# A change to a kernel

A Trainium2 kernel in raw Bass. Each change is traced through the code before it is run; then its result is given, and at the end why.

## The inputs

The reference program's inputs, by name, type and shape:

~~~text
x: float32 [32, 32, 512]
ctx_768: float32 [32, 257, 384]
mask_BxS2_bf1: bool [32, 257]
L0_xattn_Wq: float32 [512, 512]
L0_xattn_Wk: float32 [384, 512]
L0_xattn_Wv: float32 [384, 512]
L0_xattn_Wo: float32 [512, 512]
L0_attn_Wq: float32 [512, 512]
L0_attn_Wk: float32 [512, 512]
L0_attn_Wv: float32 [512, 512]
L0_attn_Wo: float32 [512, 512]
L0_attn_bo: float32 [512]
L0_ffn_n1_w: float32 [512]
L0_ffn_qkv_w: float32 [1536, 512]
L0_ffn_o_w: float32 [512, 512]
L0_ffn_n2_w: float32 [512]
L0_ffn_gate_w: float32 [8, 512]
L0_ffn_up_w: float32 [2048, 512]
L0_ffn_down_w: float32 [512, 2048]
~~~

## The kernel

This version passes the check below. Parts that the changes do not touch are left out, as marked.

~~~python
from contextlib import ExitStack
import concourse.bass as bass
from concourse import mybir
F32 = mybir.dt.float32
F32R = mybir.dt.float32r
U8 = mybir.dt.uint8
ALU = mybir.AluOpType
ACT = mybir.ActivationFunctionType
AX = mybir.AxisListType
P = 128
D = 512
KC = D // P
CC = 3
HD = 32
SEQ = 32
NB = 32
KEYS = 257
MAIN = KEYS - 1
PAIRS = NB // 2
TILES = NB * SEQ // P
HALVES = 2
HT = TILES // HALVES
HALF = HT * P
# ... lines 24 to 31 left out
CREDIT = 1
# ... lines 33 to 39 left out
USE_UP = (36, 44)
USES = 52 // 2
FREES = 36 // 2
class Chain:
    def __init__(self, eng, sem):
        self.eng, self.sem, self.base, self.n = eng, sem, 0, 0
    def step(self, ins):
        ins.then_inc(self.sem, 1)
        self.n += 1
# ... lines 49 to 51 left out
        self.before, self.per = self.base + self.n, per
# ... lines 53 to 59 left out
def stand_alone(eng, passed):
    eng.sem_inc(passed, 1)
def product(pe, out, left, right, first, last):
    pe.matmul(out, left[0], right[0], start=first, stop=False)
    pe.matmul(out, left[0], right[1], start=False, stop=False)
    return pe.matmul(out, left[1], right[0], start=False, stop=last)
class Shared:
    def __init__(self, nc, stack):
        self.raw = stack.enter_context(nc.sbuf_tensor("raw", [P, KC, D], F32))
        self.heads_raw = stack.enter_context(nc.sbuf_tensor("heads_raw", [P, KC, HALF], F32R))
# ... lines 70 to 75 stand in the diff
        self.gate_step = stack.enter_context(nc.semaphore("gate_step"))
        self.causal_step = stack.enter_context(nc.semaphore("causal_step"))
        self.unit_in = [stack.enter_context(nc.semaphore(f"unit_in{i}")) for i in range(2)]
        self.heads_in = stack.enter_context(nc.semaphore("c_heads_in"))
def load_heads(sp, shared, heads_dram, h):
    sp.dma_start(shared.heads_raw[:].bitcast(F32).rearrange("p t d -> p (t d)").rearrange("p (q n) -> p q n", q=HPAIRS),
                 heads_dram.rearrange("(h q) p n -> h p q n", h=HALVES)[bass.ds(h, 1)]
                 .rearrange("o p q n -> (o p) q n")).then_inc(shared.heads_in, 16)
def build(nc, x, ctx_main, ctx_last, mask, wq, wk, wv, units, gate, n1, n2, bo, out):
    heads_dram = nc.dram_tensor("heads_scratch", (PAIRS, P, 256), F32, kind="Internal").ap()
    vlast_dram = nc.dram_tensor("vlast_scratch", (NB, 4, P), F32, kind="Internal").ap()
    with ExitStack() as stack:
        banks = {}
        for name in ("proj0", "proj1", "tr0", "tr1", "s0", "s1", "o0", "o1"):
            banks[name] = stack.enter_context(nc.psum_tensor(name, [P, 512], F32))
        ident = stack.enter_context(nc.sbuf_tensor("ident", [P, P], F32))
        shared = Shared(nc, stack)
# ... lines 93 to 95 left out
def cross_attention(nc, banks, ident, shared, x, ctx_main, ctx_last, mask, wq, wk, wv,
# ... lines 97 to 99 left out
    with ExitStack() as stack:
        def sb(name, shape, dt=F32):
            return stack.enter_context(nc.sbuf_tensor(name, shape, dt))
        def sem(name):
            return stack.enter_context(nc.semaphore(name))
        def split_pair(name, shape):
            return sb(name + "_hi", shape, F32R), sb(name + "_lo", shape, F32R)
        proj = [banks["proj0"], banks["proj1"]]
        tr = [banks["tr0"], banks["tr1"]]
        score_bank = [banks["s0"], banks["s1"], *tr]
        out_bank = [banks["o0"], banks["o1"]]
        wv_raw, wq_raw = sb("wv_raw", [P, CC, D]), shared.raw
        wk_s, wv_s, wq_s = split_pair("wk", [P, CC, D]), split_pair("wv", [P, CC, D]), split_pair("wq", [P, KC, D])
# ... lines 113 to 118 left out
        ctx_s = [split_pair(f"ctx{i}", [P, CC, 512]) for i in range(2)]
# ... lines 120 to 123 left out
        probs = sb("probs", [P, 2, KC, KEYS])
        v_last = probs[0:NB, 0, :, 0:P]
        probs_t = sb("probs_t", [P, 2, 2, KC, P])
        x_raw = sb("x_raw", [P, D])
# ... lines 128 to 134 stand in the diff
        rstd = sb("rstd", [P, 1])
        minus_half = sb("minus_half", [P, 1])
# ... lines 137 to 143 left out
        passed_pool, passed_dve, passed_sp = sem("passed_pool"), sem("passed_dve"), sem("passed_sp")
# ... lines 145 to 159 left out
        k_done = [sem(f"k_done{i}") for i in range(2)]
        v_full = [sem(f"v_full{i}") for i in range(2)]
        v_done = [sem(f"v_done{i}") for i in range(2)]
        s_full, s_read = sem("s_full"), sem("s_read")
        bias_ready, exp_done = sem("bias_ready"), sem("exp_done")
        pt_full = [sem(f"pt_full{i}") for i in range(2)]
        pt_done = [sem(f"pt_done{i}") for i in range(2)]
# ... lines 167 to 170 left out
        def _(sp):
# ... lines 172 to 203 left out
            sp.dma_start(shared.gate_raw[:], gate).then_inc(shared.const_in, 16)
            for row, vector in zip(shared.rows, (n1, n2, bo)):
                sp.dma_start(row[:], vector.unsqueeze(0).to_broadcast([P, D])).then_inc(shared.const_in, 16)
            sp.wait_ge(w_lo, 4)
            for v in range(2):
                sp.dma_start(shared.raw[:, 2 * v:2 * v + 2, :], units[0, :, 2 * v:2 * v + 2, :]
                             ).then_inc(shared.unit_in[v], 16)
# ... lines 211 to 223 left out
            for par in range(2):
                sp.wait_ge(heads_out[par], 16 * TILES // HALVES + CREDIT)
# ... lines 226 to 229 left out
        def _(pool):
            chain = Chain(pool, pool_step)
            pool.sem_inc(v_full[1], CREDIT)
            def split_ctx(t, par):
                q = 2 * t + par
                wait(pool, s_read, 8 * q - 8 + KC)
# ... lines 236 to 239 left out
                wait(pool, v_full[1], 2 * q - 2 + CREDIT)
# ... lines 241 to 262 left out
            pool.memset(q_diag[:], 0.0).then_inc(diag_zero, 1)
            for part in gate_s:
                pool.memset(part[:].bitcast(F32), 0.0).then_inc(gate_step, 1)
            pool.memset(shared.causal[:], 0.0).then_inc(shared.causal_step, 1)
            pool.wait_ge(shared.causal_step, 1)
            for b in range(4):
                rows = slice(32 * b, 32 * b + 32)
                pool.affine_select(out=shared.causal[rows, :], in_=shared.causal[rows, :], compare_op=ALU.is_ge,
                                   fill=-BIG, base=0, pattern=[[-1, SEQ]], channel_multiplier=1
                                   ).then_inc(shared.causal_step, 1)
                pool.wait_ge(shared.causal_step, b + 2)
# ... lines 274 to 282 left out
        def _(act):
            def copy_k(t, par, j):
                q = 2 * t + par
                act.wait_ge(k_full[0], 2 * q + j + 1)
                act.activation(k_t[par][:, 2 * j, :, 0:MAIN],
                               proj[0][:].rearrange("p (b n) -> p b n", b=2), ACT.Copy).then_inc(k_done[0], 1)
            def copy_v(t, par, j):
                q = 2 * t + par
                act.wait_ge(v_full[0], 2 * q + j + 1)
                act.activation(v_sb[par][:, j, 0, :], proj[0][:], ACT.Copy).then_inc(v_done[0], 1)
            def exps(t, par, b):
# ... lines 294 to 299 left out
                last.then_inc(exp_done, 1)
            def copy_pt(t, par, b):
                q = 2 * t + par
                act.wait_ge(pt_full[0], 2 * q + b + 1)
                act.activation(probs_t[:, b, 0].rearrange("p g n -> p (g n)"), tr[0][:], ACT.Copy
                               ).then_inc(pt_done[0], 1)
            def copy_xt(t):
                act.wait_ge(xt_full, t + 1)
                act.activation(x_t[0][:].rearrange("p c n -> p (c n)"), tr[0][:], ACT.Copy).then_inc(xt_hi, 1)
# ... lines 309 to 315 left out
            for n, (raw, parts) in enumerate(((wk_raw, wk_s), (wv_raw, wv_s), (wq_raw, wq_s))):
                act.wait_ge(w_in[n], 16)
                act.activation(parts[0][:], raw[:], ACT.Copy).then_inc(w_hi, 1)
# ... lines 319 to 332 left out
            act.wait_ge(shared.const_in, 64)
            act.wait_ge(gate_step, 2)
            act.activation(gate_s[0][:, :, 0:NE], shared.gate_raw[:], ACT.Copy).then_inc(gate_step, 1)
# ... lines 336 to 362 left out
        def _(dve):
            chain = Chain(dve, dve_step)
            def copy_k(t, par, j):
                q = 2 * t + par
                dve.wait_ge(k_full[1], 2 * q + j + 1)
                dve.tensor_copy(k_t[par][:, 2 * j + 1, :, 0:MAIN],
                                proj[1][:].rearrange("p (b n) -> p b n", b=2)).then_inc(k_done[1], 1)
# ... lines 370 to 373 left out
            def copy_v(t, par, j):
                q = 2 * t + par
                dve.wait_ge(v_full[1], 2 * q + j + 1 + CREDIT)
                dve.tensor_copy(v_sb[par][:, j, 1, :], proj[1][:]).then_inc(v_done[1], 1)
            def mask_max(t, par):
                q = 2 * t + par
                dve.wait_ge(mask_ready, q + 1)
                for b in range(2):
                    for g in range(KC):
                        dve.wait_ge(s_full, 8 * q + 4 * b + g + 1)
                        stand_alone(dve, passed_dve)
                        dve.tensor_tensor_reduce(
                            out=probs[:, b, g, :], in0=score_bank[g][:, 0:KEYS], in1=mask_bias[par][:, b, :],
                            scale=1.0, scalar=-3.0e38, op0=ALU.add, op1=ALU.max,
                            accum_out=row_max[:, b, g:g + 1]).then_inc(s_read, 1)
                    dve.wait_ge(s_read, 8 * q + 4 * b + 4 + KC)
                    dve.tensor_scalar(exp_bias[:, b, :], row_max[:, b, :], -SCALE, None, ALU.mult
                                      ).then_inc(bias_ready, 1)
            def copy_pt(t, par, b):
                q = 2 * t + par
                dve.wait_ge(pt_full[1], 2 * q + b + 1)
                dve.tensor_copy(probs_t[:, b, 1].rearrange("p g n -> p (g n)"), tr[1][:]).then_inc(pt_done[1], 1)
# ... lines 396 to 410 left out
            def copy_q_rows(t):
                dve.wait_ge(q_full, t + 1)
                dve.tensor_copy(q_sb[:], tr[1][:]).then_inc(q_copied, 1)
# ... lines 414 to 420 left out
            def finish_heads(t, par):
                q = 2 * t + par
                dve.wait_ge(exp_done, 2 * q + 2)
# ... lines 424 to 444 left out
            dve.sem_inc(s_read, KC)
# ... lines 446 to 507 left out
        def _(pe):
            def keys(t, par, j, on=(0, 1)):
                q = 2 * t + par
                pe.wait_ge(ctx_ready, q + 1)
                if True:
                    for bank in on:
                        g = 2 * j + bank
                        if j == 0:
                            wait(pe, v_done[bank], 2 * q)
                        else:
                            pe.wait_ge(k_done[bank], 2 * q + 1)
                        for c in range(CC):
# ... lines 520 to 538 stand in the diff
                    pe.wait_ge(k_done[bank], 2 * q + 2)
                pe.wait_ge(k_last_ready, q + 1)
                pe.wait_ge(q_diag_ready, 2 * t + 2)
                for b in range(2):
                    for g in range(KC):
                        pe.wait_ge(s_read, 8 * q + 4 * b + g + 1)
                        pe.matmul(score_bank[g][:, 0:KEYS], q_diag[:, 4 * g + 2 * par + b, :],
                                  k_t[par][:, g, b, 0:KEYS], start=True, stop=True).then_inc(s_full, 1)
            def transpose_x(t):
                pe.wait_ge(x_hat_ready, t + 1)
                if not isinstance(t, int):
                    pe.wait_ge(s_read, 16 * t + KC - 1)
# ... lines 551 to 553 left out
            def queries(t):
                pe.wait_ge(xt_lo, t + 1)
                if not isinstance(t, int):
                    pe.wait_ge(s_read, 16 * t + KC)
                for c in range(KC):
                    last = product(pe, tr[1][:], [s[:, c, :] for s in x_t], [w[:, c, :] for w in wq_s],
                                   c == 0, c == KC - 1)
                last.then_inc(q_full, 1)
            def transpose_q(t):
                pe.wait_ge(q_copied, t + 1)
# ... lines 564 to 579 stand in the diff
                    pe.wait_ge(v_done[bank], 2 * q + 2)
                pe.wait_ge(pv_read, q + CREDIT)
                for b in range(2):
                    for c in range(2):
                        pe.wait_ge(pt_done[c], 2 * q + b + 1 + CREDIT)
                    for g in range(KC):
                        for c in range(2):
                            last = pe.matmul(out_bank[b][:, g * P:(g + 1) * P], probs_t[:, b, c, g, :],
# ... lines 588 to 599 left out
            for c in range(CC):
                last = product(pe, proj[1][:], [s[:, c, :] for s in last_s], [w[:, c, :] for w in wv_s],
                               c == 0, c == CC - 1)
# ... lines 603 to 606 left out
            keys(0, 0, 0)
            pe.wait_ge(w_lo, 4)
# ... lines 609 to 623 stand in the diff
                keys(t + 1, 0, 0, (0,))
                transpose_x(t + 1)
                keys(t + 1, 0, 0, (1,))
                queries(t + 1)
                keys(t + 1, 0, 1, (0,))
# ... lines 629 to 641 stand in the diff
    out_halves = out.rearrange("(h t p) d -> h p t d", h=HALVES, p=P)
    with ExitStack() as stack:
        def sb(name, shape, dt=F32):
            return stack.enter_context(nc.sbuf_tensor(name, shape, dt))
        def sem(name):
            return stack.enter_context(nc.semaphore(name))
        def split_pair(name, shape):
            return sb(name + "_hi", shape, F32R), sb(name + "_lo", shape, F32R)
        proj = [banks["proj0"], banks["proj1"]]
        tr = [banks["tr0"], banks["tr1"]]
        score_bank = [banks["s0"], banks["s1"]]
        out_bank = [banks["o0"], banks["o1"]]
        down_bank = score_bank + out_bank
        gate_bank, gate_t_bank = score_bank
        unit_raw = [shared.raw[:, 2 * i:2 * i + 2, :] for i in range(2)]
        unit_s = [split_pair(f"unit{i}", [P, KC, D]) for i in range(RING)]
        res = sb("res", [P, HT, D])
        y = sb("y", [P, HT, D])
        heads_s = split_pair("heads_s", [P, KC, HALF])
# ... lines 661 to 667 stand in the diff
        pt_diag = [sb(f"pt_diag{i}", [P, 16, P]) for i in range(2)]
        pr_t = sb("pr_t", [P, 16, SEQ])
        act_buf = [sb(f"act_buf{i}", [P, HALF]) for i in range(2)]
        h_s = split_pair("h_s", [P, 8, HALF])
        gate_s, causal = shared.gate_s, shared.causal
        logits = sb("logits", [NE, HALF])
        n1_all, n2_all, bo_all = shared.rows
# ... lines 675 to 678 left out
        root_in = sb("root_in", [P, 2, HT])
        rstd = sb("c_rstd", [P, 2, HT])
# ... lines 681 to 683 left out
        top = sb("top", [P, HT, NE])
        g_small = sb("g_small", [P, 5, HT])
# ... lines 686 to 692 stand in the diff
        pool_step, dve_step = sem("c_pool_step"), sem("c_dve_step")
        p_full = [sem(f"p_full{i}") for i in range(2)]
        p_free = [sem(f"p_free{i}") for i in range(2)]
# ... lines 696 to 702 stand in the diff
        pt_low, pt_high = sem("pt_low"), sem("pt_high")
        var_ready, rstd_ready = sem("c_var_ready"), sem("c_rstd_ready")
# ... lines 705 to 713 left out
        def unit_used(u, h):
# ... lines 715 to 718 left out
                return proj_full(last_use[u], h)
            if u in (11, 15):
# ... lines 721 to 726 stand in the diff
            def load_unit(h, u):
                for v in range(2):
                    wait(sp, unit_ready, 2 * (NU * h + u) + v - 1)
                    sp.dma_start(unit_raw[v], units[u, :, 2 * v:2 * v + 2, :]).then_inc(unit_in[v], 16)
            def half(h):
# ... lines 732 to 744 left out
            with sp.Fori(0, HALVES - 1) as h:
# ... lines 746 to 748 left out
                for par in range(2):
                    sp.wait_ge(shared.heads_out[par], 16 * TILES + CREDIT)
# ... lines 751 to 758 left out
            sp.wait_ge(stored, 16 * HT * HALVES + CREDIT)
        @block.gpsimd
        def _(pool):
            chain = Chain(pool, pool_step)
            def low_unit(h, u, vs=(0, 1)):
                hi, lo = unit_s[u % RING]
                for v in vs:
                    pool.wait_ge(unit_hi, 2 * (NU * h + u) + v + 1)
                    stand_alone(pool, passed_pool)
# ... lines 768 to 773 stand in the diff
                chain.step(pool.tensor_scalar(root_in[:, 0, t:t + 1], mean_var[:, t, 1:2], LN_EPS, None, ALU.add))
                chain.wait()
                pool.tensor_tensor(rstd[:, 0, t:t + 1], root_in[:, 0, t:t + 1], minus_half[:], ALU.pow
                                   ).then_inc(rstd_ready, 1)
            def root_square(h, stage, t):
                pool.wait_ge(square_ready, 8 * h + 4 * (stage - 1) + t + 1 + CREDIT)
                stand_alone(pool, passed_pool)
                chain.step(pool.tensor_scalar(root_in[:, 1, t:t + 1], square_sum[:, t:t + 1], 1.0 / D, RMS_EPS,
                                              ALU.mult, ALU.add))
                chain.wait()
# ... lines 784 to 791 stand in the diff
                chain.base = chain.before + per * h
                low_unit(h, 0)
                low_unit(h, 1, (0,))
                root_var(h, 0, 0)
                low_unit(h, 1, (1,))
                root_var(h, 0, 1)
                root_var(h, 0, 2)
# ... lines 799 to 806 stand in the diff
                root_var(h, 1, 2)
                root_square(h, 1, 1)
# ... lines 809 to 816 stand in the diff
                    low_unit(h, u)
            chain.leave(HALVES)
        @block.scalar
        def _(act):
            def high_unit(h, u, vs=(0, 1)):
                if vs[0] == 0:
                    act.wait_ge(*unit_used(u - RING, h))
                for v in vs:
                    act.wait_ge(unit_in[v], 16 * (NU * h + u + 1))
                    act.activation(unit_s[u % RING][0][:, 2 * v:2 * v + 2, :], unit_raw[v], ACT.Copy
                                   ).then_inc(unit_hi, 1)
            def high_xt(h, stage, t):
                n = 4 * stage + t
                act.wait_ge(t_full[n % 2], 6 * h + n // 2 + 1)
                act.activation(xt_s[0][:, :, t * P:(t + 1) * P],
                               tr[n % 2][:].rearrange("p (c n) -> p c n", c=KC), ACT.Copy).then_inc(t_hi, 1)
            def copy_v(h, layer, t):
                n = USE_V[layer] + t
                act.wait_ge(*proj_full(n, h))
                act.activation(v_tok[:, t, :], proj[n % 2][:], ACT.Copy).then_inc(p_free[n % 2], 1)
# ... lines 837 to 843 left out
            def copy_q(h, layer, m):
                act.wait_ge(*proj_full(USE_KQ[layer] + 2 * m + 1, h))
                act.activation(q_t[m % 2][:], proj[1][:], ACT.Copy).then_inc(p_free[1], 1)
# ... lines 847 to 855 left out
            def high_heads(h, layer, m):
                n = 4 * layer + m
                act.wait_ge(at_full[n % 2], 4 * h + n // 2 + 1)
                act.activation(heads_s[0][:, m, :], out_bank[n % 2][:], ACT.Copy).then_inc(heads_hi, 1)
            def square(h, stage, t):
# ... lines 861 to 864 left out
                act.wait_ge(square_ready, 8 * h + 4 * (stage - 1) + t + CREDIT)
                act.activation(act_buf[0][:], y[:, t, :], ACT.Square, accum_out=square_sum[:, t:t + 1]
                               ).then_inc(square_ready, 1)
            def attention(h, layer):
                ahead = (5, 9)[layer]
                for m in range(KC):
# ... lines 871 to 876 left out
                    if m == 3:
                        high_unit(h, ahead, (1,))
                    if m >= 2:
                        high_heads(h, layer, m - 2)
                    if m >= 1:
# ... lines 882 to 891 stand in the diff
                act.activation(heads_s[0][:].rearrange("p g (n i) -> p g n i", i=SEQ),
                               heads_raw.rearrange("p (n g i) -> p g n i", g=4, i=SEQ),
                               ACT.Copy).then_inc(heads_hi, 1)
                high_unit(h, 1)
                high_xt(h, 0, 0)
                high_xt(h, 0, 1)
# ... lines 898 to 910 stand in the diff
                square(h, 1, 2)
# ... lines 912 to 916 left out
                high_unit(h, 7)
# ... lines 918 to 932 left out
                act.activation(logits[:], gate_bank[0:NE, :], ACT.Copy).then_inc(logits_ready, 1)
# ... lines 934 to 956 left out
        def _(dve):
            chain = Chain(dve, dve_step)
            def low_xt(h, stage, t):
                n = 4 * stage + t
                at = slice(t * P, (t + 1) * P)
                dve.wait_ge(t_hi, 12 * h + n + 1)
                dve.tensor_tensor(xt_s[1][:, :, at], tr[n % 2][:].rearrange("p (c n) -> p c n", c=KC),
                                  xt_s[0][:, :, at].bitcast(F32), ALU.subtract).then_inc(t_free[n % 2], 1)
            def low_raw_heads(h, t):
                dve.wait_ge(heads_hi, 9 * h + 1)
                at = slice(t * P, (t + 1) * P)
                dve.tensor_tensor(heads_s[1][:, :, at].rearrange("p g (n i) -> p g n i", i=SEQ),
                                  heads_raw.rearrange("p (n g i) -> p g n i", g=4, i=SEQ)[:, :, 4 * t:4 * t + 4],
                                  heads_s[0][:, :, at].rearrange("p g (n i) -> p g n i", i=SEQ).bitcast(F32),
                                  ALU.subtract).then_inc(heads_lo, 1)
            def low_heads(h, layer, m):
                n = 4 * layer + m
                dve.wait_ge(heads_hi, 9 * h + 1 + n + 1)
                dve.tensor_tensor(heads_s[1][:, m, :], out_bank[n % 2][:], heads_s[0][:, m, :].bitcast(F32),
                                  ALU.subtract).then_inc(heads_lo, 1)
            def add_res(h, stage, t):
# ... lines 978 to 982 left out
                dve.tensor_tensor(row, proj[n % 2][:], row, ALU.add).then_inc(p_free[n % 2], 1)
# ... lines 984 to 989 left out
            def x_hat_free(h, stage, t):
                if t >= 2:
                    dve.wait_ge(t_full[t % 2], 6 * h + (4 * stage + t) // 2)
            def layer_norm(h, stage, t):
                dve.wait_ge(rstd_ready, 8 * h + 4 * stage + t + 1)
                if stage == 0:
                    x_hat_free(h, 0, t)
                    dve.tensor_scalar(x_hat[t % 2][:], res[:, t, :], mean_var[:, t, 0:1], rstd[:, 0, t:t + 1],
                                      ALU.subtract, ALU.mult).then_inc(x_hat_ready, 1)
                else:
                    dve.tensor_scalar(y[:, t, :], res[:, t, :], mean_var[:, t, 0:1], rstd[:, 0, t:t + 1],
                                      ALU.subtract, ALU.mult).then_inc(y_ready, 1)
            def rms_norm(h, stage, t):
                dve.wait_ge(rms_ready, 8 * h + 4 * (stage - 1) + t + 1)
# ... lines 1004 to 1007 left out
            def softmax(h, layer, m):
                n = 4 * layer + m
                bank = score_bank[n % 2][:].rearrange("p (n j) -> p n j", j=SEQ)
                dve.wait_ge(sc_full[n % 2], 4 * h + n // 2 + 1)
                if layer == 1:
                    chain.step(dve.tensor_tensor(masked[:], bank, causal[:].unsqueeze(1).to_broadcast([P, 16, SEQ]), ALU.add))
                    chain.wait()
                    bank = masked[:]
# ... lines 1016 to 1019 left out
            def softmax_end(h, layer, m):
# ... lines 1021 to 1029 left out
                chain.step(dve.tensor_tensor(pr[:], pr[:], r_den[:].unsqueeze(2).to_broadcast([P, 16, SEQ]), ALU.mult))
# ... lines 1031 to 1034 left out
                for b in (2, 3):
                    rows = slice(32 * b, 32 * b + 32)
# ... lines 1037 to 1051 stand in the diff
                stand_alone(dve, passed_dve)
                for t in range(HT):
                    chain.step(dve.max(top[:, t, :], gate_t_bank[:, t * NE:(t + 1) * NE]))
                chain.wait()
                chain.step(dve.tensor_copy(g_small[:, 0, :], top[:, :, 0]))
                chain.wait()
                dve.tensor_tensor(top[:], top[:], g_small[:, 0, :].unsqueeze(2).to_broadcast([P, HT, NE]),
                                  ALU.subtract).then_inc(top_ready, 1)
# ... lines 1060 to 1079 left out
            def low_h(h, f, j):
                k = 8 * f + j
                dve.wait_ge(h_hi, 16 * h + k + 1)
                dve.scalar_tensor_tensor(h_s[1][:, j, :], act_buf[j % 2][:], 0.5, h_s[0][:, j, :].bitcast(F32),
                                         ALU.mult, ALU.subtract).then_inc(h_lo, 1)
            def add_down(h, f, t):
                dve.wait_ge(down_full, 8 * h + 4 * f + t + 1 + CREDIT)
# ... lines 1087 to 1093 stand in the diff
                chain.base = chain.before + per * h
                low_raw_heads(h, 0)
# ... lines 1096 to 1114 left out
                dve.wait_ge(stored, 16 * HT * h + CREDIT)
# ... lines 1116 to 1143 left out
                for f in range(2):
# ... lines 1145 to 1152 left out
                    for t in range(HT):
                        add_down(h, f, t)
                        if f == 1:
                            dve.wait_ge(down_read, 8 * h + 4 * f + t + 1 + CREDIT)
                            dve.tensor_tensor(y[:, t, :], y[:, t, :], res[:, t, :], ALU.add).then_inc(final, 1)
            chain.leave(HALVES)
        @block.tensor
        def _(pe):
            def project(h, stage, t, cs=range(KC)):
                n = USE_WO[stage] + t
                u = (0, 4, 8)[stage]
# ... lines 1164 to 1177 stand in the diff
                    last.then_inc(p_full[n % 2], 1)
            def transpose_x(h, stage, t):
                n = 4 * stage + t
                pe.wait_ge(x_hat_ready, 12 * h + n + 1)
                pe.wait_ge(t_free[n % 2], 6 * h + n // 2 + CREDIT)
                for c in range(KC):
                    last = pe.transpose(tr[n % 2][:, c * P:(c + 1) * P], x_hat[n % 2][:, c * P:(c + 1) * P], ident[:])
                last.then_inc(t_full[n % 2], 1)
            def values(h, layer, t):
                n = USE_V[layer] + t
                u = (1, 5)[layer]
                if t == 0:
                    pe.wait_ge(unit_ready, 2 * NU * h + 2 * u + 2)
                pe.wait_ge(t_free[t % 2], 6 * h + (4 * layer + t) // 2 + 1 + CREDIT)
                pe.wait_ge(*proj_free(n, h))
                for c in range(KC):
                    last = product(pe, proj[n % 2][:], [s[:, c, t * P:(t + 1) * P] for s in xt_s],
                                   [s[:, c, :] for s in unit_s[u % RING]], c == 0, c == KC - 1)
                last.then_inc(p_full[n % 2], 1)
            def features(h, u, n, m, half=None):
                if m == 0:
                    pe.wait_ge(unit_ready, 2 * NU * h + 2 * u + 2)
                k = n - USE_UP[0]
                if k < 2:
                    pe.wait_ge(*proj_free(n, h))
                else:
                    pe.wait_ge(silu_ready, 16 * h + k - 1 + CREDIT)
                at = slice(0, HALF) if half is None else slice(half * HALF // 2, (half + 1) * HALF // 2)
                for c in range(KC):
                    last = product(pe, proj[n % 2][:, at], [s[:, c, m * P:(m + 1) * P] for s in unit_s[u % RING]],
                                   [s[:, c, at] for s in xt_s], c == 0, c == KC - 1)
                if half != 0:
                    last.then_inc(p_full[n % 2], 1)
# ... lines 1211 to 1214 left out
            def scores(h, layer, m):
# ... lines 1216 to 1223 left out
                for t in range(HT):
                    for b in range(4):
                        rows = slice(32 * b, 32 * b + 32)
                        last = pe.matmul(score_bank[n % 2][rows, t * P:(t + 1) * P],
                                         q_t[m % 2][:, t * P + 32 * b:t * P + 32 * b + 32],
                                         k_diag[m % 2][:, 4 * t + b, :], start=True, stop=True)
                last.then_inc(sc_full[n % 2], 1)
            def attend(h, layer, m):
                n = 4 * layer + m
                pe.wait_ge(pt_low, 8 * h + n + 1 + CREDIT)
                pe.wait_ge(pt_high, 8 * h + n + 1)
# ... lines 1235 to 1241 stand in the diff
                        last = pe.matmul(out_bank[n % 2][rows, t * P:(t + 1) * P],
                                         v_tok[:, t, m * P + 32 * a:m * P + 32 * a + 32],
                                         pt_diag[m % 2][:, 4 * t + a, :], start=True, stop=True)
                last.then_inc(at_full[n % 2], 1)
            def attention(h, layer):
# ... lines 1247 to 1259 left out
                    project(h, layer + 1, 1, (c,))
                attend(h, layer, 3)
# ... lines 1262 to 1269 stand in the diff
                                   c == 0, c == KC - 1)
                last.then_inc(gate_full, 1)
            def gate_transpose(h):
                pe.wait_ge(logits_ready, h + 1)
                stand_alone(pe, passed_pe)
                for t in range(HT):
# ... lines 1276 to 1278 left out
            def down(h, f):
                for d in range(2):
# ... lines 1281 to 1283 left out
                    for t in range(HT):
                        if d == 0 and f == 0:
# ... lines 1286 to 1292 stand in the diff
                            last = product(pe, down_bank[t][:], [s[:, 4 * d + c, t * P:(t + 1) * P] for s in h_s],
                                           [s[:, c, :] for s in unit_s[u % RING]],
# ... lines 1295 to 1297 left out
                        elif t == HT - 1:
# ... lines 1299 to 1301 left out
            with pe.Fori(0, HALVES) as h:
# ... lines 1303 to 1331 left out
                pe.wait_ge(t_free[1], 6 * h + 5 + CREDIT)
# ... lines 1333 to 1340 stand in the diff
                    for j in range(2 if f == 0 else 0, 8):
                        features(h, (9, 13)[f] + j // 4, USE_UP[f] + j, j % 4)
# ... lines 1343 to 1381 left out
~~~

## The check

Each version is built for the chip and then run in the instruction-level simulator with its race detector on. The run must end, and the outputs must be finite and agree with the reference within bounds. A version can fail by a data race, a semaphore race, a deadlock, NaN or inf, wrong values, a read of memory that it has not written, or a refusal by the build. The simulator fills memory that was never written with NaN and refuses most reads of bytes that still belong to an earlier tile. The race detector takes semaphore waits and drains, with what follows from them, as order. Queue order serves between TensorE's matmuls and transposes, except in the row-tile case below; on another engine it does not order a compute instruction's write after an earlier compute instruction's read, whatever the distance. It also counts as data races, when nothing orders them, two engines on one PSUM bank and 32-partition quadrant, reads included; two matmuls from different row tiles of one tiling mode into one bank and quadrant; and two Pool instructions in which different Q7 cores both read or both write the same 16 partitions, the cores being counted from each operand's start partition. A wait on an engine's compute instruction covers its earlier compute instructions. Most reads of SBUF or PSUM bytes last written under another tensor's name are refused, padding included.

## Change 1, to the kernel above

~~~diff
--- before.py
+++ after.py
@@ -70,6 +70,7 @@
         self.gate_raw = stack.enter_context(nc.sbuf_tensor("gate_raw", [P, KC, NE], F32))
         self.gate_s = [stack.enter_context(nc.sbuf_tensor(f"gate_{part}", [P, KC, P], F32R)) for part in ("hi", "lo")]
         self.rows = [stack.enter_context(nc.sbuf_tensor(name, [P, D], F32)) for name in ("n1_all", "n2_all", "bo_all")]
+        self.diag = stack.enter_context(nc.sbuf_tensor("diag", [P, 16, P], F32))
         self.causal = stack.enter_context(nc.sbuf_tensor("causal", [P, SEQ], F32))
         self.heads_out = [stack.enter_context(nc.semaphore(f"heads_out{i}")) for i in range(2)]
         self.const_in = stack.enter_context(nc.semaphore("const_in"))
@@ -128,7 +129,7 @@
         x_hat = sb("x_hat", [P, D])
         x_t = split_pair("x_t", [P, KC, P])
         q_sb = sb("q_sb", [P, D])
-        q_diag = sb("q_diag", [P, 4 * 4, P])
+        q_diag = shared.diag
         stats = sb("stats", [P, 6])
         mean_var = sb("mean_var", [P, 2])
         var_eps = sb("var_eps", [P, 1])
@@ -520,19 +521,18 @@
                             last = product(pe, proj[bank][:], [w[:, c, g * P:(g + 1) * P] for w in wk_s],
                                            [s[:, c, :] for s in ctx_s[par]], c == 0, c == CC - 1)
                         last.then_inc(k_full[bank], 1)
-            def values(t, par, bs=(0, 1)):
-                q = 2 * t + par
-                for b in bs:
-                    for bank in range(2):
-                        if b == 0:
-                            pe.wait_ge(k_done[bank], 2 * q + 2)
-                        else:
-                            pe.wait_ge(v_done[bank], 2 * q + 1)
-                        at = slice(MAIN * b + P * bank, MAIN * b + P * bank + P)
-                        for c in range(CC):
-                            last = product(pe, proj[bank][:], [s[:, c, at] for s in ctx_s[par]],
-                                           [w[:, c, :] for w in wv_s], c == 0, c == CC - 1)
-                        last.then_inc(v_full[bank], 1)
+            def values(t, par, b, on=(0, 1)):
+                q = 2 * t + par
+                for bank in on:
+                    if b == 0:
+                        pe.wait_ge(k_done[bank], 2 * q + 2)
+                    else:
+                        pe.wait_ge(v_done[bank], 2 * q + 1)
+                    at = slice(MAIN * b + P * bank, MAIN * b + P * bank + P)
+                    for c in range(CC):
+                        last = product(pe, proj[bank][:], [s[:, c, at] for s in ctx_s[par]],
+                                       [w[:, c, :] for w in wv_s], c == 0, c == CC - 1)
+                    last.then_inc(v_full[bank], 1)
             def scores(t, par):
                 q = 2 * t + par
                 for bank in range(2):
@@ -564,16 +564,16 @@
                 for g in range(KC):
                     last = pe.transpose(tr[0][:, g * P:(g + 1) * P], q_sb[:, g * P:(g + 1) * P], ident[:])
                 last.then_inc(qt_full, 1)
-            def transpose_probs(t, par):
-                q = 2 * t + par
-                pe.wait_ge(s_read, 8 * q + 8 + KC)
-                for b in range(2):
-                    pe.wait_ge(exp_done, 2 * q + b + 1)
-                    for c in range(2):
-                        pe.wait_ge(pt_done[c], 2 * q + b + CREDIT)
-                        for g in range(KC):
-                            last = pe.transpose(tr[c][:, g * P:(g + 1) * P], probs[:, b, g, c * P:(c + 1) * P], ident[:])
-                        last.then_inc(pt_full[c], 1)
+            def transpose_probs(t, par, b):
+                q = 2 * t + par
+                if b == 0:
+                    pe.wait_ge(s_read, 8 * q + 8 + KC)
+                pe.wait_ge(exp_done, 2 * q + b + 1)
+                for c in range(2):
+                    pe.wait_ge(pt_done[c], 2 * q + b + CREDIT)
+                    for g in range(KC):
+                        last = pe.transpose(tr[c][:, g * P:(g + 1) * P], probs[:, b, g, c * P:(c + 1) * P], ident[:])
+                    last.then_inc(pt_full[c], 1)
             def attend(t, par):
                 q = 2 * t + par
                 for bank in range(2):
@@ -609,15 +609,18 @@
             queries(0)
             keys(0, 0, 1)
             transpose_q(0)
-            values(0, 0)
+            values(0, 0, 0)
+            values(0, 0, 1)
             def even_pair(t):
                 scores(t, 0)
                 keys(t, 1, 0)
                 keys(t, 1, 1)
-                transpose_probs(t, 0)
-                values(t, 1, (0,))
+                transpose_probs(t, 0, 0)
+                values(t, 1, 0, (0,))
+                transpose_probs(t, 0, 1)
+                values(t, 1, 0, (1,))
                 attend(t, 0)
-                values(t, 1, (1,))
+                values(t, 1, 1)
             with pe.Fori(0, TILES - 1) as t:
                 even_pair(t)
                 scores(t, 1)
@@ -629,13 +632,16 @@
                 transpose_q(t + 1)
                 keys(t + 1, 0, 1, (1,))
                 pe.wait_ge(q_diag_ready, 2 * t + 4)
-                transpose_probs(t, 1)
-                values(t + 1, 0, (0,))
+                transpose_probs(t, 1, 0)
+                values(t + 1, 0, 0, (0,))
+                transpose_probs(t, 1, 1)
+                values(t + 1, 0, 0, (1,))
                 attend(t, 1)
-                values(t + 1, 0, (1,))
+                values(t + 1, 0, 1)
             even_pair(TILES - 1)
             scores(TILES - 1, 1)
-            transpose_probs(TILES - 1, 1)
+            for b in range(2):
+                transpose_probs(TILES - 1, 1, b)
             attend(TILES - 1, 1)
 def rest_of_layer(nc, banks, ident, shared, x, heads_dram, units, out):
     x_halves = x.rearrange("(h t p) d -> h p t d", h=HALVES, p=P)
@@ -661,7 +667,7 @@
         xt_s = sb("xt_s_hi", [P, KC, HALF], F32R), shared.heads_raw
         x_hat = [sb(f"c_x_hat{i}", [P, D]) for i in range(2)]
         q_t = [sb(f"q_t{i}", [P, HALF]) for i in range(2)]
-        k_diag = [sb(f"k_diag{i}", [P, 16, P]) for i in range(2)]
+        k_diag = [shared.diag, sb("k_diag1", [P, 16, P])]
         v_tok = sb("v_tok", [P, HT, D])
         masked = sb("masked", [P, 16, SEQ])
         pr = sb("pr", [P, 16, SEQ])
@@ -686,7 +692,7 @@
         weight = sb("weight", [P, HT])
         passed_pool, passed_dve, passed_pe = sem("c_passed_pool"), sem("c_passed_dve"), sem("c_passed_pe")
         passed_sp = sem("c_passed_sp")
-        kdiag_ready, ptdiag_ready = sem("kdiag_ready"), sem("ptdiag_ready")
+        diag_ready = sem("diag_ready")
         unit_in, heads_in = shared.unit_in, shared.heads_in
         unit_hi, unit_ready, down_half = sem("unit_hi"), sem("unit_ready"), sem("down_half")
         x_in = [sem(f"c_x_in{i}") for i in range(HT)]
@@ -696,7 +702,8 @@
         t_full = [sem(f"t_full{i}") for i in range(2)]
         t_hi, x_hat_ready = sem("t_hi"), sem("c_x_hat_ready")
         t_free = [sem(f"t_free{i}") for i in range(2)]
-        heads_hi, heads_lo = sem("heads_hi"), sem("heads_lo")
+        heads_hi, heads_whole = sem("heads_hi"), sem("heads_whole")
+        heads_lo, heads_lo_pool = sem("heads_lo"), sem("heads_lo_pool")
         sc_full = [sem(f"sc_full{i}") for i in range(2)]
         at_full = [sem(f"at_full{i}") for i in range(2)]
         shifted, exp_ready, transposed = sem("shifted"), sem("exp_ready"), sem("transposed")
@@ -721,6 +728,12 @@
                 return down_half, 2 * h + (1 if u == 11 else 2) + CREDIT
             return down_full, 8 * h + (4 if u == 12 else 8) + CREDIT
         heads_raw = shared.heads_raw[:].bitcast(F32).rearrange("p t d -> p (t d)")
+        def low_part(h, layer, m):
+            if m == 2:
+                return heads_lo_pool, 2 * h + layer + 1
+            return heads_lo, 10 * h + HT + 3 * layer + (m + 1 if m < 2 else 3)
+        def bank_read(h, n):
+            return (heads_whole, 2 * h + n // 4 + 1) if n % 4 == 2 else low_part(h, n // 4, n % 4)
         block = stack.enter_context(nc.Block())
         @block.sync
         def _(sp):
@@ -768,6 +781,11 @@
                     at = slice(2 * v, 2 * v + 2)
                     pool.tensor_tensor(lo[:, at, :], unit_raw[v], hi[:, at, :].bitcast(F32), ALU.subtract
                                        ).then_inc(unit_ready, 1)
+            def low_heads(h, layer):
+                pool.wait_ge(heads_whole, 2 * h + layer + 1)
+                stand_alone(pool, passed_pool)
+                pool.tensor_tensor(heads_s[1][:, 2, :], act_buf[1][:], heads_s[0][:, 2, :].bitcast(F32),
+                                   ALU.subtract).then_inc(heads_lo_pool, 1)
             def root_var(h, stage, t):
                 pool.wait_ge(var_ready, 8 * h + 4 * stage + t + 1)
                 stand_alone(pool, passed_pool)
@@ -784,8 +802,7 @@
                 pool.tensor_tensor(rstd[:, 1, t:t + 1], root_in[:, 1, t:t + 1], minus_half[:], ALU.pow
                                    ).then_inc(rms_ready, 1)
             chain.step(pool.memset(minus_half[:], -0.5))
-            for i in range(2):
-                pool.memset(k_diag[i][:], 0.0).then_inc(kdiag_ready, 1)
+            pool.memset(k_diag[1][:], 0.0).then_inc(diag_ready, 1)
             per = 16
             chain.enter(0, per)
             with pool.Fori(0, HALVES) as h:
@@ -799,8 +816,10 @@
                 low_unit(h, 2, (0,))
                 root_var(h, 0, 3)
                 low_unit(h, 2, (1,))
-                for u in range(3, 7):
+                for u in range(3, 6):
                     low_unit(h, u)
+                low_heads(h, 0)
+                low_unit(h, 6)
                 root_var(h, 1, 0)
                 root_var(h, 1, 1)
                 root_square(h, 1, 0)
@@ -809,8 +828,10 @@
                 root_square(h, 1, 2)
                 root_var(h, 1, 3)
                 root_square(h, 1, 3)
-                for u in range(7, 11):
+                for u in range(7, 10):
                     low_unit(h, u)
+                low_heads(h, 1)
+                low_unit(h, 10)
                 for t in range(HT):
                     root_square(h, 2, t)
                 for u in range(11, NU):
@@ -882,10 +903,11 @@
                         copy_pt(h, layer, m - 1)
                 exp(h, layer, 3)
                 high_heads(h, layer, 2)
-                high_unit(h, ahead + 1)
+                act.activation(act_buf[1][:], out_bank[0][:], ACT.Copy).then_inc(heads_whole, 1)
                 copy_pt(h, layer, 3)
+                high_unit(h, ahead + 1, (0,))
                 high_heads(h, layer, 3)
-            act.wait_ge(ptdiag_ready, 2)
+                high_unit(h, ahead + 1, (1,))
             with act.Fori(0, HALVES) as h:
                 high_unit(h, 0)
                 act.wait_ge(heads_in, 16 * h + 16)
@@ -898,13 +920,13 @@
                 high_unit(h, 2)
                 copy_v(h, 0, 0)
                 high_xt(h, 0, 2)
-                high_unit(h, 3)
                 copy_v(h, 0, 1)
                 high_xt(h, 0, 3)
+                high_unit(h, 3)
                 copy_v(h, 0, 2)
                 copy_v(h, 0, 3)
                 high_unit(h, 4)
-                act.wait_ge(kdiag_ready, 2)
+                act.wait_ge(diag_ready, 3)
                 attention(h, 0)
                 square(h, 1, 0)
                 square(h, 1, 1)
@@ -1037,15 +1059,16 @@
                     last = dve.tensor_copy(pt_diag[m % 2][rows, :, rows], pr_t[rows])
                 last.then_inc(pt_high, 1)
             def attention(h, layer):
+                if layer == 0:
+                    for t in range(HT):
+                        chain.step(dve.tensor_tensor(res[:, t, :], res[:, t, :], bo_all[:], ALU.add))
                 for m in range(KC):
                     softmax(h, layer, m)
                     if m == 3:
-                        low_heads(h, layer, 2)
+                        low_heads(h, layer, 1)
                     softmax_end(h, layer, m)
-                    if layer == 0:
-                        chain.step(dve.tensor_tensor(res[:, m, :], res[:, m, :], bo_all[:], ALU.add))
-                    if m in (1, 2):
-                        low_heads(h, layer, m - 1)
+                    if m == 1:
+                        low_heads(h, layer, 0)
                 low_heads(h, layer, 3)
             def gate_top(h):
                 dve.wait_ge(gate_t_full, h + 1)
@@ -1087,7 +1110,7 @@
                 dve.scalar_tensor_tensor(y[:, t, :], down_bank[t][:], weight[:, t:t + 1], y[:, t, :],
                                          ALU.mult, ALU.add).then_inc(down_read, 1)
             for i in range(2):
-                dve.memset(pt_diag[i][:], 0.0).then_inc(ptdiag_ready, 1)
+                dve.memset(pt_diag[i][:], 0.0).then_inc(diag_ready, 1)
             per = 63
             chain.enter(0, per)
             with dve.Fori(0, HALVES) as h:
@@ -1164,14 +1187,14 @@
                 if stage == 0:
                     if t == 0:
                         pe.wait_ge(silu_ready, 16 * h + CREDIT)
-                    pe.wait_ge(heads_lo, 12 * h + t + 1)
+                    pe.wait_ge(heads_lo, 10 * h + t + 1)
                 if cs[0] == 0:
                     pe.wait_ge(*proj_free(n, h))
                 for c in cs:
                     if t == 0 and c % 2 == 0:
                         pe.wait_ge(unit_ready, 2 * (NU * h + u) + c // 2 + 1)
                     if t == 0 and stage:
-                        pe.wait_ge(heads_lo, 12 * h + HT + 4 * (stage - 1) + c + 1)
+                        pe.wait_ge(*low_part(h, stage - 1, c))
                     last = product(pe, proj[n % 2][:], [s[:, c, t * P:(t + 1) * P] for s in heads_s],
                                    [s[:, c, :] for s in unit_s[u % RING]], c == 0, c == KC - 1)
                 if c == KC - 1:
@@ -1235,7 +1258,7 @@
                 if n < 2:
                     pe.wait_ge(down_read, 8 * h + CREDIT)
                 else:
-                    pe.wait_ge(heads_lo, 12 * h + HT + n - 1)
+                    pe.wait_ge(*bank_read(h, n - 2))
                 for t in range(HT):
                     for a in range(4):
                         rows = slice(32 * a, 32 * a + 32)
@@ -1262,8 +1285,6 @@
                 project(h, layer + 1, 0, (3,))
                 project(h, layer + 1, 1, (3,))
             def gate_logits(h):
-                for bank in range(2):
-                    pe.wait_ge(t_free[bank], 6 * h + 6 + CREDIT)
                 pe.wait_ge(shifted, 8 * h + 8)
                 for c in range(KC):
                     last = product(pe, gate_bank[:], [s[:, c, :] for s in gate_s], [s[:, c, :] for s in xt_s],
@@ -1286,7 +1307,7 @@
                             if t < 2:
                                 pe.wait_ge(top_ready, h + 1)
                             else:
-                                pe.wait_ge(heads_lo, 12 * h + 12)
+                                pe.wait_ge(*bank_read(h, 4 + t))
                         elif d == 0:
                             pe.wait_ge(down_read, 8 * h + t + 1 + CREDIT)
                         for c in range(KC):
@@ -1333,8 +1354,10 @@
                 features(h, 9, USE_UP[0], 0, half=0)
                 transpose_x(h, 2, 3)
                 features(h, 9, USE_UP[0] + 1, 1, half=0)
+                for bank in range(2):
+                    pe.wait_ge(t_free[bank], 6 * h + 6 + CREDIT)
+                features(h, 9, USE_UP[0], 0, half=1)
                 gate_logits(h)
-                features(h, 9, USE_UP[0], 0, half=1)
                 features(h, 9, USE_UP[0] + 1, 1, half=1)
                 gate_transpose(h)
                 for f in range(2):
~~~

### Trace

1. Hunks in order.
   - `shared.diag` [P,16,P] is added. `q_diag` and `k_diag[0]` become it, so one phase-2 memset goes.
   - Phase-1 TensorE: `values` and `transpose_probs` are split by b and bank and interleaved (banks proj0/1, tr0/1; `v_full`, `pt_full`).
   - `kdiag_ready` and `ptdiag_ready` merge into `diag_ready`.
   - New `heads_whole`, `heads_lo_pool`, `low_part`, `bank_read`. `heads_lo` goes from 12 to 10 per half.
   - Pool gets `low_heads`, which reads `act_buf[1]`. ScalarE copies `out_bank[0]` to `act_buf[1]`.
   - `high_unit(h, 3)` and unit `ahead + 1` move on ScalarE.
   - VectorE: the `bo_all` adds move to the front of attention, `low_heads(1)` moves later and m=2 leaves.
   - TensorE: the `t_free` waits move ahead of `features(..., half=1)`, which now precedes `gate_logits`.

2. Space. `q_diag` leaves the first phase's stack for the shared one, and `k_diag0` leaves the second's. Each phase holds 8 KiB per partition less of its own and 8 KiB more shared, so neither grows.

3. Are the off-diagonal zeros of `k_diag[0]` there? `pool.memset(q_diag[:], 0.0)` writes the same tensor under the same name. Both uses are operands whose rows are four heads of 32 features and whose 128 columns are four groups of 32. The writers of the blocks are left out; `pt_diag[m % 2][rows, :, rows]` shows the block form for the sibling buffer. If both are block-diagonal by head, every stale block is overwritten before use and the rest is zero. The printed lines are consistent with that.

4. Can a `k_diag[0]` write overtake a `q_diag` read by `scores`? Phase-2 `copy_q` and its K counterpart wait for `proj_full`, an increment on a TensorE matmul queued after every phase-1 `scores`. A wait on an engine's compute instruction covers its earlier compute instructions.

5. `diag_ready`: Pool adds 1 and VectorE 2, total 3. ScalarE waits for 3, which only all of them can meet. The old early `act.wait_ge(ptdiag_ready, 2)` is gone. Was it holding ScalarE's first phase-2 writes back from phase-1 readers? The old Pool and VectorE memsets at the block's start, into phase-local space, had no wait either, so the printed code already rests on the block boundary for that. VectorE's later `pt_diag` block writes follow scores, which need ScalarE's K and Q copies after the wait for 3.

6. `heads_lo` per half: 4 from `low_raw_heads`, then m=0,1,3 per layer, 10 in all. h=0: layer 0 gives 5,6,7 and layer 1 gives 8,9,10. `low_part(0,0,0)` = 0+4+0+1 = 5; m=1 gives 6; m=3 gives 7. Layer 1: 8, 9, 10. For h=1 add 10. `project` stage 0 waits for 10h+t+1. `heads_hi` stays 9 per half, since the extra copy increments `heads_whole` instead.

7. `bank_read`. Attend n=2: heads_lo 5; n=3: 6; n=4: `heads_whole` 1; n=5: 7; n=6: 8; n=7: 9. `down` t=2 (bank o0, last n=6): `heads_whole` 2; t=3 (o1, n=7): heads_lo 10. The last reader of the m=2 bank is now ScalarE's whole copy, queued after its `high_heads(2)`, so the count covers both reads. VectorE no longer reads that bank's n=2. While ScalarE reads o0 for n=2, VectorE's read of n=0 is over, because attend 2 waited for it; its n=1 and n=3 reads are in o1.

8. `act_buf[1]`: write after read?
   - Half 1, layer 0: VectorE's `low_h` reads precede its `add_down`; `attend` n<2 waits `down_read, 8 * h + CREDIT`, and ScalarE waits for `at_full`.
   - Layer 1: Pool's layer-0 read → `heads_lo_pool` → `project` c=2 → later TensorE instructions → `at_full` for n=6 → ScalarE.
   - The feed-forward writes follow project stage 2 likewise. `square` uses only `act_buf[0]`.

9. Pool's new op takes `act_buf[1]`, `heads_s[0]` and `heads_s[1]`, all SBUF, so it keeps the Trainium skill's rule that GpSimd cannot touch PSUM. Its output `heads_s[1][:, 2, :]` was read by the previous stage's `project`, which TensorE queued before the attend whose `at_full` leads to `heads_whole`. Every operand starts at partition 0. In the next half, ScalarE's raw-head writes come after TensorE products that followed the `heads_lo_pool` wait.

10. Does Pool's place deadlock? Pool: units 3 to 5, `low_heads(0)`, unit 6. ScalarE: unit 5's second part at m=3, then `high_heads(2)`, whole copy, `copy_pt(3)`, unit 6. SP's load of unit 6 needs `unit_ready` 11 and 12, both from unit 5, so no circle. TensorE's project c=2 needs Pool, which needs attend 2, unit 5 and, through ScalarE's `exp(h, layer, 3)`, `scores(h, layer, 3)`, which TensorE queued before attend 2. Layer 1 repeats it with 9 and 10. Delaying `high_unit(h, 3)` holds back only a unit after the value unit 1; `root_var(h, 0, 3)` sits before `low_unit(h, 3)` on Pool.

11. VectorE order. `low_heads(1)` now follows `softmax(3)`'s wait on `sc_full`. Would TensorE need it before `scores(3)`? `attend(3)` needs it, and so does project c=1. The loop body is partly left out; the old c=2 already needed a `low_heads` placed after the same wait, and project ties up both proj banks until c=3, so the K and Q of m=3 must come first. No circle shows.

12. `bo_all` adds now precede `softmax(0)`'s waits and write `res` in place, which `layer_norm` read on the same engine. Queue order does not cover that. Is a wait left between? `low_xt(h, 0, 3)` waits `t_hi, 12 * h + n + 1`; `t_hi` follows `t_full`, which follows `x_hat_ready` 12h+4, on that read. All four `low_xt` must be issued before attention, since softmax needs scores that need the low parts. So the reads are ordered before the adds. `bo_all` arrives through ScalarE's `const_in, 64` and the same `t_hi` path. The step count stays 4, so `per = 63` holds, and later chain waits cover the adds.

13. Phase-1 interleave. `values(t,1,0,(0,))` needs `k_done[0]` 2q+2; for t=0, q=1, that is 4, ScalarE's `copy_k(0,1,1)`. It now stands before the b=1 transposes. A circle would need ScalarE to place that copy after `copy_pt` b=1; its loop is left out, and `keys(t, 1, 1)` is already issued before both. Bank 1 stays after both transposes. `pt_done` for b=1 needs only the copy of b=0. `v_full[1]`'s last increment is still bank 1 of b=1, so `split_ctx` keeps its meaning. `v_sb[par]` belongs to the other pair than the pending attend.

14. Gate. `features(half=1)` reads xt columns of t=2,3 and stands behind both `t_free` 6h+6 waits; `gate_logits` follows on the same queue. The second start flag in proj0 clears bits, not the finished first half.

15. Forecast. Nothing printed breaks. The riskiest new access is the early in-place add on `res`, closed by `dve.wait_ge(t_hi, 12 * h + n + 1)`. What remains is ScalarE's unseen phase-1 order (hang) and the unseen block writers (wrong values). A pass is expected.

Verdict before the run: it passes the check (chance of passing: 82 in 100).

### Result

The version passed the check.

## Why change 1 passed

A near version failed with a semaphore race:

~~~text
SemaphoreRace: Pool (I-1961) increments semaphore 190:heads_lo from 6 to 7 and is not ordered after PE (I-3951)'s wait for it >= 6, which can be met by DVE (I-3012) (incremented it to 6) and also by this update: on hardware the wait may pass after either.
~~~

From that version to this one (the hunks that bear on the fault; 2 others are left out):

~~~diff
--- before.py
+++ after.py
@@ -703,5 +703,6 @@
         t_hi, x_hat_ready = sem("t_hi"), sem("c_x_hat_ready")
         t_free = [sem(f"t_free{i}") for i in range(2)]
-        heads_hi, heads_lo, heads_whole = sem("heads_hi"), sem("heads_lo"), sem("heads_whole")
+        heads_hi, heads_whole = sem("heads_hi"), sem("heads_whole")
+        heads_lo, heads_lo_pool = sem("heads_lo"), sem("heads_lo_pool")
         sc_full = [sem(f"sc_full{i}") for i in range(2)]
         at_full = [sem(f"at_full{i}") for i in range(2)]
@@ -728,4 +729,10 @@
             return down_full, 8 * h + (4 if u == 12 else 8) + CREDIT
         heads_raw = shared.heads_raw[:].bitcast(F32).rearrange("p t d -> p (t d)")
+        def low_part(h, layer, m):
+            if m == 2:
+                return heads_lo_pool, 2 * h + layer + 1
+            return heads_lo, 10 * h + HT + 3 * layer + (m + 1 if m < 2 else 3)
+        def bank_read(h, n):
+            return (heads_whole, 2 * h + n // 4 + 1) if n % 4 == 2 else low_part(h, n // 4, n % 4)
         block = stack.enter_context(nc.Block())
         @block.sync
@@ -779,5 +786,5 @@
                 stand_alone(pool, passed_pool)
                 pool.tensor_tensor(heads_s[1][:, 2, :], act_buf[1][:], heads_s[0][:, 2, :].bitcast(F32),
-                                   ALU.subtract).then_inc(heads_lo, 1)
+                                   ALU.subtract).then_inc(heads_lo_pool, 1)
             def root_var(h, stage, t):
                 pool.wait_ge(var_ready, 8 * h + 4 * stage + t + 1)
@@ -1188,5 +1195,5 @@
                         pe.wait_ge(unit_ready, 2 * (NU * h + u) + c // 2 + 1)
                     if t == 0 and stage:
-                        pe.wait_ge(heads_lo, 12 * h + HT + 4 * (stage - 1) + c + 1)
+                        pe.wait_ge(*low_part(h, stage - 1, c))
                     last = product(pe, proj[n % 2][:], [s[:, c, t * P:(t + 1) * P] for s in heads_s],
                                    [s[:, c, :] for s in unit_s[u % RING]], c == 0, c == KC - 1)
@@ -1252,5 +1259,5 @@
                     pe.wait_ge(down_read, 8 * h + CREDIT)
                 else:
-                    pe.wait_ge(heads_lo, 12 * h + HT + n - 1)
+                    pe.wait_ge(*bank_read(h, n - 2))
                 for t in range(HT):
                     for a in range(4):
~~~

The easiest place to break is the low part of m=2, which moved from VectorE to Pool.

In the near version Pool's `low_heads` ended in `.then_inc(heads_lo, 1)`, beside VectorE's. In half 0 VectorE brings `heads_lo` to 4 with `low_raw_heads`, to 5 with m=0 and to 6 with m=1. Pool waits only for `heads_whole`, which follows attend n=2. That attend waited for `12 * h + HT + n - 1` = 5, which covers m=0. Nothing put Pool's step after VectorE's m=1 step or after TensorE's wait for 6, so either could supply the 6. The message names the wait: Pool's 6 to 7 "is not ordered after PE (I-3951)'s wait for it >= 6". The wait is likely attend n=3 or project c=1; both came to 6, and the message does not say which.

Here Pool increments `heads_lo_pool`, and `low_part` sends m=2 there. `heads_lo` keeps one engine, VectorE: 4 + 3 + 3 = 10 per half. For m=2, `bank_read` uses `heads_whole`, which only ScalarE increments. Each of the three has one incrementing engine, so a count names one instruction.

On a chip. No chip run of this version is shown, and a pass in the simulator leaves that open.

The trace in hindsight. The forecast was right.

Steps 6 and 7 decided it, and their counts hold: 5, 6, 7, 8, 9, 10, with `heads_whole` 1 and 2. They count increments but never say that separate semaphores keep Pool's step from meeting a `heads_lo` wait, which is the near version's fault. Only step 5 argues that kind of race, for `diag_ready`, where the one wait is for the full 3.

Steps 3, 11 and 13 rest partly on left-out lines: the block writers, the TensorE attention loop and ScalarE's first-phase order. Step 12 infers where the `low_xt` calls stand. The pass settles these doubts for the simulator: no hang and no wrong values beyond the bounds.

To carry over. When part of a counted sequence moves to another engine, check whether its increment is ordered after an earlier count's wait or after the increments which that wait counts; if it is ordered after neither, equal totals do not help, and a semaphore per incrementing engine does.
